# Semaphore counting for the last polar iteration in a chunk-parallel recurrent attention plus FFN layer

A Trainium2 kernel in raw Bass, reviewed for correctness before it was run.

## The reference

~~~python
import numpy as np
import jax
import jax.numpy as jnp
def _softmax(x, axis=-1):
    return jax.nn.softmax(x, axis=axis)
def _gelu(x):
    return jax.nn.gelu(x, approximate=True)
def _silu(x):
    return jax.nn.silu(x)
def _sigmoid(x):
    return jax.nn.sigmoid(x)
def _layernorm(x, axis=-1, eps=1e-05):
    m = jnp.mean(x, axis=axis, keepdims=True)
    v = jnp.var(x, axis=axis, keepdims=True)
    return (x - m) / jnp.sqrt(v + eps)
def _scatter_add(tgt, idx, src, axis=0):
    return tgt.at[idx].add(src)
def _segment_sum(src, seg, n):
    return jax.ops.segment_sum(src, seg, n)
kernel_name = 'mk_prb_d1_jaxref_r8_68d156'
def setup_inputs(seed: int=0):
    np.random.seed(seed)
    _w = jnp.asarray
    def _L0_attn_setup():
        import jax, jax.numpy as jnp
        import numpy as np
        EPS = 1e-06
        def rms(z):
            return z / jnp.sqrt(jnp.mean(z * z, axis=-1, keepdims=True) + EPS)
        def polar_orthogonal(W, iters=12):
            X = W / (jnp.linalg.norm(W) + 1e-08)
            def body(X, _):
                Xn = 1.5 * X - 0.5 * (X @ X.T @ X)
                return (Xn, None)
            X, _ = jax.lax.scan(body, X, None, length=iters)
            return X
        def _reference_tuple_inner(x, Wq, Wv, Wc, identity, W_lh, W_rh):
            B, T, C = x.shape
            O_lh = polar_orthogonal(W_lh)
            O_rh = polar_orthogonal(W_rh)
            q = jnp.einsum('btc,dc->btd', x, Wq)
            v = jnp.einsum('btc,dc->btd', x, Wv)
            def step(h, q_t):
                h_new = rms(h @ O_lh.T + q_t @ O_rh.T)
                return (h_new, h_new)
            h0 = jnp.broadcast_to(identity, (B, C))
            _, qs = jax.lax.scan(step, h0, jnp.swapaxes(q, 0, 1))
            qs = jnp.swapaxes(qs, 0, 1)
            Y = jnp.einsum('btc,dc->btd', qs * v, Wc)
            return (Y, qs)
        key = jax.random.key(seed)
        ks = jax.random.split(key, 8)
        B, T, C = (4, 512, 128)
        s = 1.0 / np.sqrt(C)
        x = jax.random.normal(ks[0], (B, T, C), dtype=jnp.float32)
        Wq = jax.random.normal(ks[1], (C, C), dtype=jnp.float32) * s
        Wv = jax.random.normal(ks[2], (C, C), dtype=jnp.float32) * s
        Wc = jax.random.normal(ks[3], (C, C), dtype=jnp.float32) * s
        identity = jax.random.uniform(ks[4], (C,), dtype=jnp.float32)
        W_lh = jax.random.normal(ks[5], (C, C), dtype=jnp.float32) * s
        W_rh = jax.random.normal(ks[6], (C, C), dtype=jnp.float32) * s
        return {'x': x, 'Wq': Wq, 'Wv': Wv, 'Wc': Wc, 'identity': identity, 'W_lh': W_lh, 'W_rh': W_rh}
    _L0_attn_in = _L0_attn_setup()
    def _L0_ffn_setup():
        import jax, jax.numpy as jnp
        import numpy as np
        INPUT_SIZE = 128
        OUTPUT_SIZE = 128
        key = jax.random.key(seed)
        kx, kt, kp, ktn, kpn = jax.random.split(key, 5)
        x = jax.random.normal(kx, (8, 256, INPUT_SIZE), dtype=jnp.float32)
        theta = jax.random.normal(kt, (INPUT_SIZE, OUTPUT_SIZE), dtype=jnp.float32) * 0.02
        phi = jax.random.normal(kp, (INPUT_SIZE, OUTPUT_SIZE), dtype=jnp.float32) * 0.02
        theta_noise = jax.random.normal(ktn, (INPUT_SIZE, OUTPUT_SIZE), dtype=jnp.float32) * 0.01
        phi_noise = jax.random.normal(kpn, (INPUT_SIZE, OUTPUT_SIZE), dtype=jnp.float32) * 0.01
        return {'x': x, 'theta': theta, 'phi': phi, 'theta_noise': theta_noise, 'phi_noise': phi_noise}
    _L0_ffn_in = _L0_ffn_setup()
    _d = {'L0_attn_x': _L0_attn_in['x'], 'L0_attn_Wq': _L0_attn_in['Wq'], 'L0_attn_Wv': _L0_attn_in['Wv'], 'L0_attn_Wc': _L0_attn_in['Wc'], 'L0_attn_identity': _L0_attn_in['identity'], 'L0_attn_W_lh': _L0_attn_in['W_lh'], 'L0_attn_W_rh': _L0_attn_in['W_rh'], 'L0_ffn_theta': _L0_ffn_in['theta'], 'L0_ffn_phi': _L0_ffn_in['phi'], 'L0_ffn_theta_noise': _L0_ffn_in['theta_noise'], 'L0_ffn_phi_noise': _L0_ffn_in['phi_noise']}
    _x0 = _d['L0_attn_x']
    _d['L0_attn_x'] = jax.random.normal(jax.random.fold_in(jax.random.key(seed), 1), (8, 512, 128), dtype=_x0.dtype)
    del _x0
    return _d
def reference(L0_attn_x, L0_attn_Wq, L0_attn_Wv, L0_attn_Wc, L0_attn_identity, L0_attn_W_lh, L0_attn_W_rh, L0_ffn_theta, L0_ffn_phi, L0_ffn_theta_noise, L0_ffn_phi_noise):
    def _L0_attn_ref(x, Wq, Wv, Wc, identity, W_lh, W_rh):
        import jax, jax.numpy as jnp
        import numpy as np
        EPS = 1e-06
        def rms(z):
            return z / jnp.sqrt(jnp.mean(z * z, axis=-1, keepdims=True) + EPS)
        def polar_orthogonal(W, iters=12):
            X = W / (jnp.linalg.norm(W) + 1e-08)
            def body(X, _):
                Xn = 1.5 * X - 0.5 * (X @ X.T @ X)
                return (Xn, None)
            X, _ = jax.lax.scan(body, X, None, length=iters)
            return X
        def _reference_tuple_inner(x, Wq, Wv, Wc, identity, W_lh, W_rh):
            B, T, C = x.shape
            O_lh = polar_orthogonal(W_lh)
            O_rh = polar_orthogonal(W_rh)
            q = jnp.einsum('btc,dc->btd', x, Wq)
            v = jnp.einsum('btc,dc->btd', x, Wv)
            def step(h, q_t):
                h_new = rms(h @ O_lh.T + q_t @ O_rh.T)
                return (h_new, h_new)
            h0 = jnp.broadcast_to(identity, (B, C))
            _, qs = jax.lax.scan(step, h0, jnp.swapaxes(q, 0, 1))
            qs = jnp.swapaxes(qs, 0, 1)
            Y = jnp.einsum('btc,dc->btd', qs * v, Wc)
            return (Y, qs)
        return _reference_tuple_inner(x, Wq, Wv, Wc, identity, W_lh, W_rh)[0]
    def _L0_ffn_ref(x, theta, phi, theta_noise, phi_noise):
        import jax, jax.numpy as jnp
        import numpy as np
        INPUT_SIZE = 128
        OUTPUT_SIZE = 128
        real = jnp.einsum('bti,io->bto', x, jnp.cos(theta + theta_noise))
        imag = jnp.einsum('bti,io->bto', x, jnp.sin(phi + phi_noise))
        return jnp.sqrt(real * real + imag * imag)
    x = L0_attn_x
    xn = _layernorm(x, axis=-1)
    x = x + _L0_attn_ref(xn, L0_attn_Wq, L0_attn_Wv, L0_attn_Wc, L0_attn_identity, L0_attn_W_lh, L0_attn_W_rh) + _L0_ffn_ref(xn, L0_ffn_theta, L0_ffn_phi, L0_ffn_theta_noise, L0_ffn_phi_noise)
    return x
_drawn_inputs = setup_inputs
def setup_inputs(seed=0):
    import zlib
    import numpy as np
    out = dict(_drawn_inputs(seed))
    spreads = {}
    factors = {'L0_attn_identity': 4.661, 'L0_ffn_theta': 8.0, 'L0_ffn_theta_noise': 8.0}
    for name, (base, spread) in spreads.items():
        noise = np.random.default_rng([zlib.crc32(name.encode()), seed]).standard_normal(out[name].shape)
        drawn = base * np.exp(spread * noise) if base else spread * noise
        out[name] = jnp.asarray(drawn.astype(out[name].dtype))
    for name, factor in factors.items():
        out[name] = (out[name] * factor).astype(out[name].dtype)
    return out
~~~

## The kernel before

This version failed with a semaphore race:

~~~text
SemaphoreRace: DVE (I-2569) waits for semaphore $118 next_done >= 46, which can be met by PE (I-4259) (incremented it to 45), PE (I-4260) (incremented it to 46) and also by PE (I-4259) (incremented it to 45), PE (I-4260) (incremented it to 46), PE (I-4263) (incremented it to 47), PE (I-4264) (incremented it to 48): on hardware the wait may pass after either.
~~~

~~~python
from contextlib import ExitStack
import math
import concourse.bass as bass
from concourse import mybir
ALU = mybir.AluOpType
ACT = mybir.ActivationFunctionType
F32 = mybir.dt.float32
I32 = mybir.dt.int32
AX = mybir.AxisListType
LN_EPS = 1e-5
RMS_EPS = 1e-6
NORM_EPS = 1e-8
POLAR_ITERS = 12
STEPS = 16
WARM = 4
TOL = 4e-6
TWO_PI_A = 6.28125
TWO_PI_B = 0.0019350051879882812
TWO_PI_C = 2.0 * math.pi - TWO_PI_A - TWO_PI_B
ROUND = 12582912.0
SIN_MAX = 3.1415925
SIN_ITERS = 2
LN_ITER = 1
def bass_layer(nc, x, Wq, Wv, Wc, identity, W_lh, W_rh, theta, phi, theta_noise, phi_noise, out):
    B, T, C = x.shape
    P = C
    NCHUNK = T // STEPS
    GROUPS = B * NCHUNK // P
    GB = B // GROUPS
    TILES = GROUPS * STEPS
    GW = GROUPS * P
    BANK = 512
    BT = BANK // P
    BATCHES = TILES // BT
    XQ = 4
    QS = STEPS // XQ
    FFN_PASSES = 2
    FC = P // FFN_PASSES
    assert P == 128 and GROUPS == 2 and GB * NCHUNK == P and WARM == FFN_PASSES + 2
    ctx = ExitStack()
    with ctx:
        def sb(name, shape, dt=F32):
            return ctx.enter_context(nc.sbuf_tensor(name, shape, dt))
        def sem(name):
            return ctx.enter_context(nc.semaphore(name))
        bank = [ctx.enter_context(nc.psum_tensor(f"bank{i}", [P, BANK], F32)) for i in range(8)]
        X = sb("X", [P, GROUPS, STEPS, C])
        XN = sb("XN", [P, GROUPS, STEPS, C])
        XF = sb("XF", [P, GROUPS, STEPS, C])
        OUT = sb("OUT", [P, GROUPS, STEPS, C])
        XNT = sb("XNT", [P, STEPS * GW])
        UT = sb("UT", [P, STEPS * GW])
        VT = sb("VT", [P, STEPS * GW])
        WT = sb("WT", [P, STEPS * GW])
        RT = sb("RT", [P, STEPS * GW])
        EDGE = [sb(f"EDGE{g}", [P, GB, NCHUNK + 1]) for g in range(GROUPS)]
        EDGE_RI = [sb(f"EDGE_RI{g}", [P, GB, NCHUNK + 1]) for g in range(GROUPS)]
        START = [sb(f"START{g}", [P, P]) for g in range(GROUPS)]
        SQ = [sb(f"SQ{g}", [P, P]) for g in range(GROUPS)]
        MIX = [sb(f"MIX{g}", [P, P]) for g in range(GROUPS)]
        Q = [sb(f"Q{g}", [P, P]) for g in range(GROUPS)]
        DIFF = [sb(f"DIFF{g}", [P, P]) for g in range(GROUPS)]
        STATS = sb("STATS", [P, TILES, 6])
        MV = sb("MV", [P, TILES, 2])
        SD = sb("SD", [P, TILES])
        RSTD = sb("RSTD", [P, TILES])
        WQ = sb("WQ", [P, P])
        WV = sb("WV", [P, P])
        WC = sb("WC", [P, P])
        WVT = sb("WVT", [P, P])
        WCT = sb("WCT", [P, P])
        MT = sb("MT", [P, P])
        WP = [sb(f"WP{m}", [P, P]) for m in range(2)]
        PX = [sb(f"PX{m}", [P, P]) for m in range(2)]
        PXT = [[sb(f"PXT{m}_{par}", [P, P]) for m in range(2)] for par in range(2)]
        PP = [sb(f"PP{m}", [P, P]) for m in range(2)]
        SSW = sb("SSW", [P, 2])
        NRM = sb("NRM", [P, 2])
        NRE = sb("NRE", [P, 2])
        NRI = sb("NRI", [P, 2])
        H0 = sb("H0", [P, 1])
        IDENT = sb("IDENT", [P, P])
        IDENT15 = sb("IDENT15", [P, P])
        ONES_WIDE = sb("ONES_WIDE", [P, BANK])
        ONES = ONES_WIDE[:, 0:P]
        MEAN = sb("MEAN", [P, P])
        EPS_MEAN = sb("EPS_MEAN", [P, P])
        EPS_LN = sb("EPS_LN", [P, 1])
        ANG = sb("ANG", [P, 2, P])
        NOISE = sb("NOISE", [P, 2, P])
        TURN = sb("TURN", [P, 2, P])
        CS = sb("CS", [P, FFN_PASSES, 2, FC])
        FSQ = sb("FSQ", [P, 2, 2 * FC])
        FS = sb("FS", [P, 2, FC])
        FR = sb("FR", [P, 2, FC])
        PV = sb("PV", [P, 2, P])
        RINV = sb("RINV", [P, TILES])
        SAME = sb("SAME", [P, GROUPS])
        SAMES = sb("SAMES", [1, GROUPS])
        FLAG = sb("FLAG", [1, 2], I32)
        x_view = x.rearrange("(g b) (k j) c -> g (b k) j c", g=GROUPS, j=STEPS)
        out_view = out.rearrange("(g b) (k j) c -> g (b k) j c", g=GROUPS, j=STEPS)
        names = """wp_loaded w_loaded h0_loaded ang_loaded ones_ready consts_ready ident_ready id15_ready
            polar_ss polar_tot polar_nrm polar_inv polar_nre wp_transposed w_transposed wt_copied
            gram_done pp_done next_done px_copied pxt_copied
            stats_done mv_done sd_done rstd_done xn_done xt_done xt_copied mt_done mt_copied
            u_done u_copied_act u_copied_dve v_done v_copied ang_sum turn_a turn_b turn_c turn_d cs_done
            ffn_done ffn_sq ffn_sum ffn_root xf_done h0_placed edge_init start_saved
            pv_done rt_done rinv_done y_done out_done
            same_e same_d same_q same_done same_tot same_row flag_ready stored""".split()
        S = {n: sem(n) for n in names}
        x_loaded = [sem(f"x_loaded{q}") for q in range(XQ)]
        w_ready = [sem(f"w_ready{g}") for g in range(GROUPS)]
        y_ready = [sem(f"y_ready{g}") for g in range(GROUPS)]
        m_ready = [sem(f"m_ready{g}") for g in range(GROUPS)]
        sq_ready = [sem(f"sq_ready{g}") for g in range(GROUPS)]
        q_ready = [sem(f"q_ready{g}") for g in range(GROUPS)]
        s_ready = [sem(f"s_ready{g}") for g in range(GROUPS)]
        r_ready = [sem(f"r_ready{g}") for g in range(GROUPS)]
        ri_ready = [sem(f"ri_ready{g}") for g in range(GROUPS)]
        OT = PXT[POLAR_ITERS % 2]
        GRAM, NEXT, NEXTT, PRE = bank[0:2], bank[2:4], bank[4:6], bank[6:8]
        Y, SUM, SIDE, ROW_R = bank[0:2], bank[2:4], bank[4:6], bank[6:8]
        def cols(j, g):
            return slice(j * GW + g * P, j * GW + (g + 1) * P)
        def split(ap):
            return ap.rearrange("p (b k) -> p b k", b=GB)
        def edge_new(buf):
            return buf[:, :, 1:NCHUNK + 1]
        def edge_old(buf):
            return buf[:, :, 0:NCHUNK]
        def state(j, g):
            return edge_new(EDGE[g]) if j == STEPS - 1 else split(WT[:, cols(j, g)])
        LAGS = 4
        def slots():
            for n in range(TILES + LAGS):
                yield n, *divmod(n, GROUPS)
        def passes(eng, one_pass):
            with eng.Fori(0, FFN_PASSES) as p:
                one_pass(p, "ffn", 0)
            one_pass(FFN_PASSES, "v", 0)
            one_pass(WARM - 1, "out", 0)
        def more_passes(eng, one_pass):
            eng.wait_ge(S["flag_ready"], 1)
            more = eng.value_load(FLAG[0:1, 0:1], min_val=0, max_val=1)
            with eng.If(more > 0):
                with eng.Fori(WARM, NCHUNK - 1) as p:
                    one_pass(p, "", 0)
                one_pass(NCHUNK - 1, "out", 1)
            eng.end_ifs()
        block = ctx.enter_context(nc.Block())
        @block.sync
        def _(sp):
            sp.dma_start(WP[0][:, :], W_lh).then_inc(S["wp_loaded"], 16)
            for q in range(XQ):
                for g in range(GROUPS):
                    sp.dma_start(X[:, g, q * QS:(q + 1) * QS, :],
                                 x_view[g, :, q * QS:(q + 1) * QS, :]).then_inc(x_loaded[q], 16)
                if q == 0:
                    for src, dst in ((Wv, WV), (Wc, WC), (Wq, WQ)):
                        sp.dma_start(dst[:, :], src).then_inc(S["w_loaded"], 16)
            def store(t):
                for j in range(QS, STEPS + 1, QS):
                    sp.wait_ge(S["out_done"], t * TILES + j * GROUPS)
                    for g in range(GROUPS):
                        sp.dma_start(out_view[g, :, j - QS:j, :],
                                     OUT[:, g, j - QS:j, :]).then_inc(S["stored"], 16)
                sp.wait_ge(S["stored"], 16 * (t + 1) * XQ * GROUPS)
            store(0)
            sp.wait_ge(S["flag_ready"], 1)
            more = sp.value_load(FLAG[0:1, 0:1], min_val=0, max_val=1)
            with sp.If(more > 0):
                store(1)
            sp.end_ifs()
        @block.gpsimd
        def _(pool):
            pool.memset(IDENT[:, :], 0.0).then_inc(S["ident_ready"], 1)
            pool.wait_ge(S["ident_ready"], 1)
            pool.affine_select(out=IDENT[:, :], in_=IDENT[:, :], compare_op=ALU.not_equal, fill=1.0, base=0,
                               pattern=[[-1, P]], channel_multiplier=1).then_inc(S["ident_ready"], 1)
            for b in range(BATCHES):
                pool.wait_ge(S["rstd_done"], b + 1)
                for t in range(b * BT, (b + 1) * BT):
                    j, g = divmod(t, GROUPS)
                    pool.tensor_scalar(XN[:, g, j, :], X[:, g, j, :], MV[:, t, 0:1], RSTD[:, t:t + 1],
                                       ALU.subtract, ALU.mult).then_inc(S["xn_done"], 1)
            def one_pass(p, side, again):
                for g in range(GROUPS):
                    pool.wait_ge(ri_ready[g], p + 1)
                    pool.tensor_tensor(split(START[g][:, :]), edge_new(EDGE[g]), edge_new(EDGE_RI[g]),
                                       ALU.mult).then_inc(S["start_saved"], 1)
                for n, j, g in slots():
                    if side == "out" and n < TILES:
                        pool.wait_ge(w_ready[g], p * STEPS + j + 1)
                        if again * TILES + n >= 2:
                            pool.wait_ge(S["y_done"], again * TILES + n - 1)
                        pool.tensor_tensor(split(PV[:, n % 2, :]), split(VT[:, cols(j, g)]), state(j, g),
                                           ALU.mult).then_inc(S["pv_done"], 1)
                    if j < STEPS - 1:
                        pool.wait_ge(r_ready[g], p * STEPS + j + 1)
                        pool.tensor_tensor(Q[g][:, :], RT[:, cols(j, g)], RT[:, cols(j, g)],
                                           ALU.mult).then_inc(q_ready[g], 1)
                    m = n - 3
                    if side == "ffn" and 0 <= m < TILES:
                        pool.wait_ge(S["ffn_root"], p * TILES + m + 1)
                        mj, mg = divmod(m, GROUPS)
                        pool.tensor_tensor(XF[:, mg, mj, bass.ds(p * FC, FC)], X[:, mg, mj, bass.ds(p * FC, FC)],
                                           FR[:, m % 2, :], ALU.add).then_inc(S["xf_done"], 1)
            pool.wait_ge(S["edge_init"], 2 * GROUPS)
            passes(pool, one_pass)
            more_passes(pool, one_pass)
        @block.scalar
        def _(act):
            act.dma_start(WP[1][:, :], W_rh).then_inc(S["wp_loaded"], 16)
            for src, dst in ((theta, ANG[:, 0, :]), (phi, ANG[:, 1, :]),
                             (theta_noise, NOISE[:, 0, :]), (phi_noise, NOISE[:, 1, :])):
                act.dma_start(dst, src).then_inc(S["ang_loaded"], 16)
            act.dma_start(H0[:, :], identity.rearrange("(c a) -> c a", a=1)).then_inc(S["h0_loaded"], 16)
            act.wait_ge(S["polar_tot"], 1)
            act.activation(NRM[:, :], PRE[0][:, 0:2], ACT.Sqrt).then_inc(S["polar_nrm"], 1)
            act.wait_ge(S["turn_d"], 1)
            for a in range(2):
                act.activation(CS[:, :, a, :], ANG[:, a, :].rearrange("p (h c) -> p h c", h=FFN_PASSES),
                               ACT.Sin).then_inc(S["cs_done"], 1)
            for it in range(SIN_ITERS, POLAR_ITERS + 2):
                b = it - LN_ITER - 1
                if 0 <= b < BATCHES:
                    act.wait_ge(S["mv_done"], (b + 1) * BT)
                    act.activation(SD[:, b * BT:(b + 1) * BT], MV[:, b * BT:(b + 1) * BT, 1:2], ACT.Sqrt,
                                   bias=EPS_LN[:, :]).then_inc(S["sd_done"], 1)
                if it < POLAR_ITERS - 1:
                    for m in range(2):
                        act.wait_ge(S["next_done"], it * 4 + 2 * m + 1)
                        act.copy(PX[m][:, :], NEXT[m][:, 0:P]).then_inc(S["px_copied"], 1)
                b = it - LN_ITER - 3
                if 0 <= b < BATCHES:
                    act.wait_ge(S["xt_done"], b + 1)
                    act.copy(XNT[:, b * BANK:(b + 1) * BANK], PRE[b % 2][:, :]).then_inc(S["xt_copied"], 1)
            for i in range(0, BATCHES, 2):
                act.wait_ge(S["u_done"], i + 1)
                act.copy(UT[:, i * BANK:(i + 1) * BANK], bank[4 + i % 4][:, :]).then_inc(S["u_copied_act"], 1)
            def one_pass(p, side, again):
                for n, j, g in slots():
                    if n < TILES:
                        act.wait_ge(w_ready[g], p * STEPS + j + 1)
                        act.activation(split(SQ[g][:, :]), state(j, g), ACT.Square).then_inc(sq_ready[g], 1)
                    m = n - 1
                    if side == "ffn" and 0 <= m < TILES:
                        act.wait_ge(S["ffn_done"], p * TILES + m + 1)
                        if m >= 2:
                            act.wait_ge(S["ffn_sum"], p * TILES + m - 1)
                        act.activation(FSQ[:, m % 2, :], SIDE[m % 2][:, 0:2 * FC], ACT.Square).then_inc(S["ffn_sq"], 1)
                    if side == "v" and 0 <= m < TILES:
                        act.wait_ge(S["v_done"], m + 1)
                        act.copy(VT[:, m * P:(m + 1) * P], SIDE[m % 2][:, 0:P]).then_inc(S["v_copied"], 1)
                    m = n - 2
                    if side == "ffn" and 0 <= m < TILES:
                        act.wait_ge(S["ffn_sum"], p * TILES + m + 1)
                        if m >= 2:
                            act.wait_ge(S["xf_done"], p * TILES + m - 1)
                        act.activation(FR[:, m % 2, :], FS[:, m % 2, :], ACT.Sqrt).then_inc(S["ffn_root"], 1)
                    if n < TILES:
                        act.wait_ge(s_ready[g], p * STEPS + j + 1)
                        act.activation(RT[:, cols(j, g)], SUM[g][:, 0:P], ACT.Sqrt).then_inc(r_ready[g], 1)
            passes(act, one_pass)
            more_passes(act, one_pass)
        @block.vector
        def _(dve):
            dve.memset(ONES_WIDE[:, :], 1.0).then_inc(S["ones_ready"], 1)
            dve.memset(MEAN[:, :], 1.0 / C).then_inc(S["consts_ready"], 1)
            dve.memset(EPS_MEAN[:, :], RMS_EPS / C).then_inc(S["consts_ready"], 1)
            dve.memset(EPS_LN[:, :], LN_EPS).then_inc(S["consts_ready"], 1)
            for g in range(GROUPS):
                dve.memset(EDGE[g][:, :, :], 0.0).then_inc(S["edge_init"], 1)
                dve.memset(EDGE_RI[g][:, :, :], 1.0).then_inc(S["edge_init"], 1)
            dve.wait_ge(S["ident_ready"], 2)
            dve.tensor_scalar(IDENT15[:, :], IDENT[:, :], 1.5, None, ALU.mult).then_inc(S["id15_ready"], 1)
            dve.wait_ge(S["wp_loaded"], 2 * 16)
            for m in range(2):
                dve.tensor_tensor_reduce(out=PP[m][:, :], in0=WP[m][:, :], in1=WP[m][:, :], scale=1.0, scalar=0.0,
                                         op0=ALU.mult, op1=ALU.add,
                                         accum_out=SSW[:, m:m + 1]).then_inc(S["polar_ss"], 1)
            dve.wait_ge(S["polar_nrm"], 1)
            dve.tensor_scalar(NRE[:, :], NRM[:, :], NORM_EPS, None, ALU.add).then_inc(S["polar_nre"], 1)
            dve.wait_ge(S["polar_nre"], 1)
            dve.reciprocal(NRI[:, :], NRE[:, :]).then_inc(S["polar_inv"], 1)
            dve.wait_ge(S["polar_inv"], 1)
            dve.wait_ge(S["wp_transposed"], 1)
            for m in range(2):
                dve.tensor_scalar(PX[m][:, :], WP[m][:, :], NRI[:, m:m + 1], None,
                                  ALU.mult).then_inc(S["px_copied"], 1)
            for m in range(2):
                dve.tensor_scalar(PXT[0][m][:, :], PRE[1][:, m * P:(m + 1) * P], NRI[:, m:m + 1], None,
                                  ALU.mult).then_inc(S["pxt_copied"], 1)
            def angles_sum():
                dve.wait_ge(S["ang_loaded"], 4 * 16)
                dve.tensor_tensor(ANG[:, :, :], ANG[:, :, :], NOISE[:, :, :], ALU.add).then_inc(S["ang_sum"], 1)
                dve.wait_ge(S["ang_sum"], 1)
                dve.tensor_scalar(ANG[:, 0, :], ANG[:, 0, :], math.pi / 2, None, ALU.add).then_inc(S["ang_sum"], 1)
                dve.wait_ge(S["ang_sum"], 2)
                dve.tensor_scalar(TURN[:, :, :], ANG[:, :, :], 0.5 / math.pi, ROUND, ALU.mult,
                                  ALU.add).then_inc(S["turn_a"], 1)
            def angles_turns():
                dve.wait_ge(S["turn_a"], 1)
                dve.tensor_scalar(TURN[:, :, :], TURN[:, :, :], ROUND, None, ALU.subtract).then_inc(S["turn_b"], 1)
                dve.wait_ge(S["turn_b"], 1)
                for n, part in enumerate((TWO_PI_A, TWO_PI_B, TWO_PI_C)):
                    dve.scalar_tensor_tensor(out=ANG[:, :, :], in0=TURN[:, :, :], scalar=-part, in1=ANG[:, :, :],
                                             op0=ALU.mult, op1=ALU.add).then_inc(S["turn_c"], 1)
                    dve.wait_ge(S["turn_c"], n + 1)
                dve.tensor_scalar(ANG[:, :, :], ANG[:, :, :], SIN_MAX, -SIN_MAX, ALU.min,
                                  ALU.max).then_inc(S["turn_d"], 1)
            def place_h0():
                dve.wait_ge(S["h0_loaded"], 16)
                dve.wait_ge(S["edge_init"], 2 * GROUPS)
                for g in range(GROUPS):
                    dve.tensor_scalar(EDGE[g][:, :, 0:1], EDGE[g][:, :, 0:1], H0[:, 0:1], None,
                                      ALU.add).then_inc(S["h0_placed"], 1)
                    dve.wait_ge(S["h0_placed"], g + 1)
                    dve.sem_inc(ri_ready[g], 1)
            def weights_transposed():
                dve.wait_ge(S["w_transposed"], 1)
                dve.tensor_copy(WVT[:, :], PRE[1][:, 2 * P:3 * P]).then_inc(S["wt_copied"], 1)
                dve.tensor_copy(WCT[:, :], PRE[1][:, 3 * P:4 * P]).then_inc(S["wt_copied"], 1)
            def row_stats(b, half):
                if 0 <= b < BATCHES:
                    dve.wait_ge(x_loaded[b * BT // GROUPS // QS], 16 * GROUPS)
                    for t in range(b * BT + half * BT // 2, b * BT + (half + 1) * BT // 2):
                        j, g = divmod(t, GROUPS)
                        dve.bn_stats(STATS[:, t, :], X[:, g, j, :]).then_inc(S["stats_done"], 1)
            def row_mean_var(b):
                if 0 <= b < BATCHES:
                    for t in range(b * BT, (b + 1) * BT):
                        dve.wait_ge(S["stats_done"], t + 1)
                        dve.bn_aggr(MV[:, t, :], STATS[:, t, :]).then_inc(S["mv_done"], 1)
            def row_rstd(b):
                if 0 <= b < BATCHES:
                    dve.wait_ge(S["sd_done"], b + 1)
                    dve.reciprocal(RSTD[:, b * BT:(b + 1) * BT],
                                   SD[:, b * BT:(b + 1) * BT]).then_inc(S["rstd_done"], 1)
            dve.wait_ge(S["id15_ready"], 1)
            for it in range(POLAR_ITERS):
                for m in range(2):
                    dve.wait_ge(S["gram_done"], it * 2 + m + 1)
                    dve.scalar_tensor_tensor(out=PP[m][:, :], in0=GRAM[m][:, 0:P], scalar=-0.5,
                                             in1=IDENT15[:, :], op0=ALU.mult, op1=ALU.add).then_inc(S["pp_done"], 1)
                if it == 0:
                    angles_sum()
                if it == 1:
                    weights_transposed()
                row_mean_var(it - LN_ITER - 1)
                row_stats(it - LN_ITER, 0)
                for m in range(2):
                    if it < SIN_ITERS:
                        dve.wait_ge(S["next_done"], it * 4 + 2 * m + 1)
                        dve.tensor_copy(PX[m][:, :], NEXT[m][:, 0:P]).then_inc(S["px_copied"], 1)
                    dve.wait_ge(S["next_done"], it * 4 + 2 * m + 2)
                    dve.tensor_copy(PXT[(it + 1) % 2][m][:, :], NEXTT[m][:, 0:P]).then_inc(S["pxt_copied"], 1)
                if it == 0:
                    angles_turns()
                if it == 1:
                    place_h0()
                row_rstd(it - LN_ITER - 1)
                row_stats(it - LN_ITER, 1)
            dve.wait_ge(S["mt_done"], 1)
            dve.tensor_copy(MT[:, :], GRAM[0][:, 0:P]).then_inc(S["mt_copied"], 1)
            for i in range(1, BATCHES, 2):
                dve.wait_ge(S["u_done"], i + 1)
                dve.tensor_copy(UT[:, i * BANK:(i + 1) * BANK], bank[4 + i % 4][:, :]).then_inc(S["u_copied_dve"], 1)
            def one_pass(p, side, again):
                for n, j, g in slots():
                    i = p * STEPS + j
                    if n < TILES and j == 0:
                        dve.wait_ge(ri_ready[g], p + 1)
                        dve.wait_ge(y_ready[g], i + 1)
                        dve.tensor_tensor(split(MIX[g][:, :]), split(Y[g][:, 0:P]), edge_old(EDGE_RI[g]),
                                          ALU.mult).then_inc(m_ready[g], 1)
                        dve.wait_ge(m_ready[g], i + 1)
                        dve.tensor_tensor(WT[:, cols(j, g)], MIX[g][:, :], UT[:, cols(j, g)],
                                          ALU.add).then_inc(w_ready[g], 1)
                    elif n < TILES:
                        dve.wait_ge(r_ready[g], i)
                        dve.tensor_tensor(MIX[g][:, :], UT[:, cols(j, g)], RT[:, cols(j - 1, g)],
                                          ALU.mult).then_inc(m_ready[g], 1)
                        dve.wait_ge(y_ready[g], i + 1)
                        dve.wait_ge(m_ready[g], i + 1)
                        if j == STEPS - 1:
                            dve.wait_ge(S["start_saved"], (p + 1) * GROUPS)
                        dve.tensor_tensor(state(j, g), split(MIX[g][:, :]), split(Y[g][:, 0:P]),
                                          ALU.add).then_inc(w_ready[g], 1)
                    m = n - 2
                    if side == "ffn" and 0 <= m < TILES:
                        dve.wait_ge(S["ffn_sq"], p * TILES + m + 1)
                        if m >= 2:
                            dve.wait_ge(S["ffn_root"], p * TILES + m - 1)
                        dve.tensor_tensor(FS[:, m % 2, :], FSQ[:, m % 2, 0:FC], FSQ[:, m % 2, FC:2 * FC],
                                          ALU.add).then_inc(S["ffn_sum"], 1)
                    m = n - 3
                    if side == "out" and 0 <= m < TILES:
                        base = again * TILES
                        mj, mg = divmod(m, GROUPS)
                        dve.wait_ge(S["rinv_done"], base + m + 1)
                        dve.wait_ge(S["y_done"], base + m + 1)
                        dve.scalar_tensor_tensor(out=OUT[:, mg, mj, :], in0=SIDE[m % 2][:, 0:P],
                                                 scalar=RINV[:, m:m + 1], in1=XF[:, mg, mj, :],
                                                 op0=ALU.mult, op1=ALU.add).then_inc(S["out_done"], 1)
                    m = n - 2
                    if side == "out" and 0 <= m < TILES:
                        dve.wait_ge(S["rt_done"], again * TILES + m + 1)
                        dve.reciprocal(RINV[:, m:m + 1], ROW_R[m % 2][:, 0:1]).then_inc(S["rinv_done"], 1)
                    if j == STEPS - 1:
                        dve.wait_ge(r_ready[g], i + 1)
                        dve.reciprocal(edge_new(EDGE_RI[g]), split(RT[:, cols(j, g)])).then_inc(ri_ready[g], 1)
            dve.wait_ge(S["u_copied_act"], BATCHES // 2)
            dve.wait_ge(S["u_copied_dve"], BATCHES // 2)
            passes(dve, one_pass)
            for g in range(GROUPS):
                dve.wait_ge(ri_ready[g], WARM + 1)
                dve.tensor_tensor(split(DIFF[g][:, :]), edge_new(EDGE[g]), edge_new(EDGE_RI[g]),
                                  ALU.mult).then_inc(S["same_e"], 1)
            for g in range(GROUPS):
                dve.wait_ge(S["same_e"], g + 1)
                dve.tensor_tensor(DIFF[g][:, :], DIFF[g][:, :], START[g][:, :], ALU.subtract).then_inc(S["same_d"], 1)
            for g in range(GROUPS):
                dve.wait_ge(S["same_d"], g + 1)
                dve.tensor_tensor(DIFF[g][:, :], DIFF[g][:, :], DIFF[g][:, :], ALU.mult).then_inc(S["same_q"], 1)
            for g in range(GROUPS):
                dve.wait_ge(S["same_q"], g + 1)
                dve.tensor_scalar(DIFF[g][:, :], DIFF[g][:, :], TOL * TOL, None, ALU.is_le, ALU.add,
                                  accum_out=SAME[:, g:g + 1]).then_inc(S["same_done"], 1)
            dve.wait_ge(S["same_tot"], 1)
            dve.tensor_copy(SAMES[:, :], SUM[1][0:1, 0:GROUPS]).then_inc(S["same_row"], 1)
            dve.wait_ge(S["same_row"], 1)
            dve.tensor_tensor(SAMES[:, 0:1], SAMES[:, 0:1], SAMES[:, 1:2], ALU.add).then_inc(S["same_row"], 1)
            dve.wait_ge(S["same_row"], 2)
            dve.tensor_scalar(FLAG[:, 0:1], SAMES[:, 0:1], GROUPS * P * P - 0.5, None,
                              ALU.is_lt).then_inc(S["flag_ready"], 1)
            dve.wait_ge(S["stored"], 16 * XQ * GROUPS)
            more_passes(dve, one_pass)
        @block.tensor
        def _(pe):
            def keep_warm(n):
                for _ in range(n):
                    pe.matmul(bank[0][:, :], ONES_WIDE[:, 0:P], ONES_WIDE[:, :], start=True, stop=True)
            pe.wait_ge(S["ones_ready"], 1)
            keep_warm(3)
            pe.wait_ge(S["polar_ss"], 2)
            pe.matmul(PRE[0][:, 0:2], ONES[:, :], SSW[:, :], start=True, stop=True).then_inc(S["polar_tot"], 1)
            pe.wait_ge(S["ident_ready"], 2)
            for m in range(2):
                last = pe.transpose(PRE[1][:, m * P:(m + 1) * P], WP[m][:, :], IDENT[:, :])
            last.then_inc(S["wp_transposed"], 1)
            keep_warm(1)
            def transpose_tiles(b, half):
                if not 0 <= b < BATCHES:
                    return
                if b < 2:
                    pe.wait_ge(S["polar_nrm"], 1)
                    pe.wait_ge(S["wt_copied"], 2)
                else:
                    pe.wait_ge(S["xt_copied"], b - 1)
                for k in range(half * BT // 2, (half + 1) * BT // 2):
                    j, g = divmod(b * BT + k, GROUPS)
                    pe.wait_ge(S["xn_done"], b * BT + k + 1)
                    last = pe.transpose(PRE[b % 2][:, k * P:(k + 1) * P], XN[:, g, j, :], IDENT[:, :])
                if half:
                    last.then_inc(S["xt_done"], 1)
            for it in range(POLAR_ITERS):
                for m in range(2):
                    pe.wait_ge(S["px_copied"], it * 2 + m + 1)
                    pe.matmul(GRAM[m][:, 0:P], PX[m][:, :], PX[m][:, :], start=True,
                              stop=True).then_inc(S["gram_done"], 1)
                if it == 1:
                    pe.wait_ge(S["w_loaded"], 3 * 16)
                    pe.wait_ge(S["pxt_copied"], 2)
                    for i, w in enumerate((WV, WC)):
                        last = pe.transpose(PRE[1][:, (2 + i) * P:(3 + i) * P], w[:, :], IDENT[:, :])
                    last.then_inc(S["w_transposed"], 1)
                transpose_tiles(it - LN_ITER - 2, 0)
                for m in range(2):
                    pe.wait_ge(S["pxt_copied"], it * 2 + m + 1)
                    pe.wait_ge(S["pp_done"], it * 2 + m + 1)
                    if it < POLAR_ITERS - 1:
                        pe.matmul(NEXT[m][:, 0:P], PXT[it % 2][m][:, :], PP[m][:, :], start=True,
                                  stop=True).then_inc(S["next_done"], 1)
                    else:
                        pe.sem_inc(S["next_done"], 1)
                    pe.matmul(NEXTT[m][:, 0:P], PP[m][:, :], PXT[it % 2][m][:, :], start=True,
                              stop=True).then_inc(S["next_done"], 1)
                transpose_tiles(it - LN_ITER - 2, 1)
            pe.wait_ge(S["pxt_copied"], POLAR_ITERS * 2 + 2)
            pe.matmul(GRAM[0][:, 0:P], WQ[:, :], OT[1][:, :], start=True, stop=True).then_inc(S["mt_done"], 1)
            for b in range(POLAR_ITERS - LN_ITER - 2, BATCHES):
                transpose_tiles(b, 0)
                transpose_tiles(b, 1)
            pe.wait_ge(S["mt_copied"], 1)
            pe.wait_ge(S["xt_copied"], BATCHES)
            for i in range(BATCHES):
                if i >= 4:
                    pe.wait_ge(S["u_copied_dve"] if i % 2 else S["u_copied_act"], i // 2 - 1)
                pe.matmul(bank[4 + i % 4][:, :], MT[:, :], XNT[:, i * BANK:(i + 1) * BANK], start=True,
                          stop=True).then_inc(S["u_done"], 1)
            pe.wait_ge(S["h0_placed"], GROUPS)
            for g in range(GROUPS):
                pe.matmul(split(Y[g][:, 0:P]), OT[0][:, :], edge_old(EDGE[g]), start=True,
                          stop=True).then_inc(y_ready[g], 1)
            pe.wait_ge(S["cs_done"], 2)
            pe.wait_ge(S["u_copied_act"], BATCHES // 2)
            pe.wait_ge(S["u_copied_dve"], BATCHES // 2)
            def one_pass(p, side, again):
                for n, j, g in slots():
                    if n < TILES:
                        pe.wait_ge(w_ready[g], p * STEPS + j + 1)
                        w = edge_old(EDGE[g]) if j == STEPS - 1 else state(j, g)
                        pe.matmul(split(Y[g][:, 0:P]), OT[0][:, :], w, start=True,
                                  stop=True).then_inc(y_ready[g], 1)
                        if j:
                            pe.wait_ge(q_ready[g], p * (STEPS - 1) + j)
                        q = Q[g][:, :] if j else ONES
                        pe.matmul(SUM[g][:, 0:P], EPS_MEAN[:, :], q, start=True, stop=False)
                        pe.wait_ge(sq_ready[g], p * STEPS + j + 1)
                        pe.matmul(SUM[g][:, 0:P], MEAN[:, :], SQ[g][:, :], start=False,
                                  stop=True).then_inc(s_ready[g], 1)
                        if side == "ffn":
                            if n >= 2:
                                pe.wait_ge(S["ffn_sq"], p * TILES + n - 1)
                            pe.matmul(SIDE[n % 2][:, 0:2 * FC].rearrange("r (h a c) -> r h a c", h=1, a=2),
                                      XNT[:, cols(j, g)], CS[:, bass.ds(p, 1), :, :],
                                      start=True, stop=True).then_inc(S["ffn_done"], 1)
                        if side == "v":
                            if n >= 2:
                                pe.wait_ge(S["v_copied"], n - 1)
                            pe.matmul(SIDE[n % 2][:, 0:P], WVT[:, :], XNT[:, cols(j, g)],
                                      start=True, stop=True).then_inc(S["v_done"], 1)
                    m = n - 1
                    if side == "out" and 0 <= m < TILES:
                        base = again * TILES
                        mj, mg = divmod(m, GROUPS)
                        pe.wait_ge(r_ready[mg], p * STEPS + mj + 1)
                        if base + m >= 2:
                            pe.wait_ge(S["rinv_done"], base + m - 1)
                        pe.matmul(ROW_R[m % 2][:, 0:1], RT[0:1, cols(mj, mg)], ONES_WIDE[0:1, 0:1],
                                  start=True, stop=True).then_inc(S["rt_done"], 1)
                        pe.wait_ge(S["pv_done"], base + m + 1)
                        if base + m >= 2:
                            pe.wait_ge(S["out_done"], base + m - 1)
                        pe.matmul(SIDE[m % 2][:, 0:P], PV[:, m % 2, :], WCT[:, :],
                                  start=True, stop=True).then_inc(S["y_done"], 1)
            passes(pe, one_pass)
            pe.wait_ge(S["same_done"], GROUPS)
            pe.matmul(SUM[1][:, 0:GROUPS], ONES[:, :], SAME[:, :], start=True, stop=True).then_inc(S["same_tot"], 1)
            more_passes(pe, one_pass)
_INS = ['L0_attn_x', 'L0_attn_Wq', 'L0_attn_Wv', 'L0_attn_Wc', 'L0_attn_identity', 'L0_attn_W_lh', 'L0_attn_W_rh',
        'L0_ffn_theta', 'L0_ffn_phi', 'L0_ffn_theta_noise', 'L0_ffn_phi_noise']
_OUTS = [((8, 512, 128), 'float32')]
def kernel(**inputs):
    import numpy as _np
    import concourse.bacc as _bacc
    from concourse import mybir as _mybir
    from concourse.bass_utils import run_bass_kernel_spmd as _run
    nc = _bacc.Bacc("TRN2", target_bir_lowering=False, num_devices=1)
    arrays, args = {}, []
    for name in _INS:
        a = _np.ascontiguousarray(inputs[name])
        arrays[f"in_{name}_dram"] = a
        args.append(nc.dram_tensor(f"in_{name}_dram", a.shape, _mybir.dt.from_np(a.dtype), kind="ExternalInput").ap())
    for i, (shape, dtype) in enumerate(_OUTS):
        dt = _mybir.dt.from_np(_np.dtype(dtype))
        args.append(nc.dram_tensor(f"out_{i}_dram", shape, dt, kind="ExternalOutput").ap())
    bass_layer(nc, *args)
    r = _run(nc, [arrays], core_ids=[0])
    return r.results[0]["out_0_dram"]
~~~

## The change

The last Newton–Schulz iteration needs only the transposed iterate, so the NEXT product is left out there. The earlier version kept the `next_done` count level with a bare semaphore increment on the tensor queue. This version drops that filler, so every `next_done` increment comes from a matmul completion, and gives the vector engine's last-iteration waits their own thresholds. The rest of the layer is unchanged: layernorm, chunked recurrence with a convergence flag, two-pass FFN, output projection and stores.

~~~diff
--- before.py
+++ after.py
@@ -353,9 +353,10 @@
                 for m in range(2):
                     if it < SIN_ITERS:
                         dve.wait_ge(S["next_done"], it * 4 + 2 * m + 1)
                         dve.tensor_copy(PX[m][:, :], NEXT[m][:, 0:P]).then_inc(S["px_copied"], 1)
-                    dve.wait_ge(S["next_done"], it * 4 + 2 * m + 2)
+                    last = it == POLAR_ITERS - 1
+                    dve.wait_ge(S["next_done"], it * 4 + (m + 1 if last else 2 * m + 2))
                     dve.tensor_copy(PXT[(it + 1) % 2][m][:, :], NEXTT[m][:, 0:P]).then_inc(S["pxt_copied"], 1)
                 if it == 0:
                     angles_turns()
                 if it == 1:
@@ -482,10 +483,8 @@
                     pe.wait_ge(S["pp_done"], it * 2 + m + 1)
                     if it < POLAR_ITERS - 1:
                         pe.matmul(NEXT[m][:, 0:P], PXT[it % 2][m][:, :], PP[m][:, :], start=True,
                                   stop=True).then_inc(S["next_done"], 1)
-                    else:
-                        pe.sem_inc(S["next_done"], 1)
                     pe.matmul(NEXTT[m][:, 0:P], PP[m][:, :], PXT[it % 2][m][:, :], start=True,
                               stop=True).then_inc(S["next_done"], 1)
                 transpose_tiles(it - LN_ITER - 2, 1)
             pe.wait_ge(S["pxt_copied"], POLAR_ITERS * 2 + 2)
~~~

## The check

The check is the build for the chip, then a run in the instruction-level simulator with its race detector on. The run must end, and the outputs must be finite and agree with the reference within bounds. The ways it can end:

A. it passes
B. a data race: two accesses to the same memory (SBUF, PSUM or DRAM) that nothing orders, a PSUM bank conflict among them
C. a semaphore race: a wait that different increments can meet, or an increment or clear that is not ordered with a wait and can change what the wait sees
D. deadlock or hang: instructions wait on each other for ever, whether the build finds the cycle, the simulator stops, or the run times out
E. NaN or inf turns up in an output or on the way
F. wrong values: finite, but they differ from the reference by more than the check allows
G. a read of memory that was never written or still holds another tile's data, or an access out of bounds
H. the build refuses the kernel: no space, an operand or instruction that the hardware rules do not allow, or a check of the builder such as low-precision accumulation
I. the chip stops the program with an error

## The review, before the run

**The changed count.** Iterations 0 to 10 give four matmul increments each, so `next_done` stands at 44. The last iteration gives two, 45 and 46, from NEXTT[0] and NEXTT[1]. The vector engine waits for `it * 4 + (m + 1 ...)`, which is 45 and then 46. ScalarE waits only under `it < POLAR_ITERS - 1`, at most 40 + 3 = 43. Every increment is now a PE matmul and completes in order, so the reported ambiguity is gone. The name `last` in the vector function collides with nothing.

**Polar buffers.**
- `pxt_copied` ends at 2 + 24 = 26, which PE awaits before the MT product.
- `px_copied` ends at 2 + 4 + 18 = 24, which the last GRAM needs.
- NEXT banks 2 and 3 are last read at iteration 10, before they become SUM.
- NEXTT and PRE are drained before the U products reuse banks 4 to 7.

**Other mixed increments.** `ri_ready` takes one `sem_inc` and then reciprocal increments. Each reciprocal follows `start_saved`, so it cannot meet an earlier Pool wait. Waits on DMA counts always ask for the full sum.

**Recurrence.**
- Y, SUM, SQ, Q, WT, RT and EDGE are ordered by `w_ready`, `y_ready`, `q_ready`, `s_ready`, `r_ready` and `start_saved`.
- `q_ready` counts 15 per pass against waits of `p * (STEPS - 1) + j`.
- `y_ready` starts one ahead, as required.
- The output pass uses `base + m >= 2` correctly across a repeat.

**FFN ring buffers at the boundary from pass 0 to pass 1.** All have two slots, and their reuse waits are skipped for `m < 2`, so another chain must cover the wrap.
- SIDE and FSQ: DVE finishes all FS adds of pass 0 before its first `w_ready` of pass 1, and PE and ACT wait on that. Safe.
- FS: DVE's first FS write of pass 1 follows `r_ready` from ACT in pass 1, after ACT's last root. Safe.
- FR is written by ACT and read by Pool. In pass 0, Pool reads `FR[:, 0, :]` for m = 30 at its slot 33. The strongest wait of ACT on Pool in pass 0 is at m = 31, `xf_done >= 30`, which covers tiles 0 to 29 only.

In pass 1, ACT writes `FR[:, 0, :]` for m = 0 at slot 2, with `if m >= 2: act.wait_ge(S["xf_done"], ...)` skipped. Its earlier waits there are on `w_ready`, `ffn_done`, `ffn_sum` and the `s_ready` of slots 0 and 1.
- DVE before that point waits on `ri_ready` (its own), `r_ready`, `y_ready`, `m_ready` and `ffn_sq`. Its `start_saved` wait comes only at j = 15.
- PE in slots 0 and 1 has j = 0, so `if j: pe.wait_ge(q_ready[g], ...)` is skipped. Its last `q_ready` waits in pass 0 reach Pool's slots 28 and 29.

No chain therefore leads from Pool's tile-30 read to ACT's overwrite. Slot 3, m = 1, is covered: ACT has by then waited for the slot-2 `s_ready`, which follows Pool's pass-1 Q. Only FR slot 0 is open. `eng.Fori` is a per-engine loop and shows no barrier.

In practice Pool reads early and values would be right, but a happens-before detector should report this write-after-read. The earlier failure lay in the polar phase, so it does not show that the passes were ever checked.

**Numerics and space.** The unnormalised state, `EPS_MEAN` with Q, and the late 1/r agree with the reference. A step contracts by roughly 0.7, so four passes of 16 steps suffice, and the flag covers the rest. SBUF use is about 172 KiB per partition. FLAG and SAME are written before they are read.

**Least trust:** the FR ring across the two FFN passes, between ScalarE and GpSimd.

A 0.34, B 0.53, C 0.05, D 0.02, E 0.01, F 0.02, G 0.01, H 0.01, I 0.01

Forecast: B

## The result

The version failed with a data race.

~~~text
RaceCondition: Single-core race (core 0)
WRITE(FR) without proper synchronization with prior op READ(FR) which is Pool instruction #102, but this WRITE is only synchronized with Pool instructions through #101.
Prior Instruction I-620 :  PL TensorTensor out=[dt.float32@XF_set:R[Pool_tmp_627][[4096, 128], [1, 64]]] in=[dt.float32@X_set:R[Pool_tmp_625][[4096, 128], [1, 64]], dt.float32@FR_set:[[128, 128], [1, 64]]] op=AluOpType.add  update:S[xf_done]++1
Current Instruction I-1265 : ACT Activation wait:S[ffn_sum]>=R[Activation_tmp_1250] out=[dt.float32@FR_set:[[128, 128], [1, 64]]] in=[dt.float32@FS_set:[[128, 128], [1, 64]], 0, 1, 0] func=ActivationFunctionType.Sqrt  update:S[ffn_root]++1
~~~

## The repair

A later version passed the same check. Against the failing version:

~~~diff
--- before.py
+++ after.py
@@ -132,6 +132,7 @@
         def state(j, g):
             return edge_new(EDGE[g]) if j == STEPS - 1 else split(WT[:, cols(j, g)])
         LAGS = 4
+        TWO = 2
         def slots():
             for n in range(TILES + LAGS):
                 yield n, *divmod(n, GROUPS)
@@ -174,6 +175,7 @@
             sp.end_ifs()
         @block.gpsimd
         def _(pool):
+            pool.sem_inc(S["xf_done"], TWO)
             pool.memset(IDENT[:, :], 0.0).then_inc(S["ident_ready"], 1)
             pool.wait_ge(S["ident_ready"], 1)
             pool.affine_select(out=IDENT[:, :], in_=IDENT[:, :], compare_op=ALU.not_equal, fill=1.0, base=0,
@@ -202,7 +204,7 @@
                                            ALU.mult).then_inc(q_ready[g], 1)
                     m = n - 3
                     if side == "ffn" and 0 <= m < TILES:
-                        pool.wait_ge(S["ffn_root"], p * TILES + m + 1)
+                        pool.wait_ge(S["ffn_root"], p * TILES + m + 1 + TWO)
                         mj, mg = divmod(m, GROUPS)
                         pool.tensor_tensor(XF[:, mg, mj, bass.ds(p * FC, FC)], X[:, mg, mj, bass.ds(p * FC, FC)],
                                            FR[:, m % 2, :], ALU.add).then_inc(S["xf_done"], 1)
@@ -212,6 +214,8 @@
         @block.scalar
         def _(act):
             act.dma_start(WP[1][:, :], W_rh).then_inc(S["wp_loaded"], 16)
+            act.sem_inc(S["ffn_sq"], TWO)
+            act.sem_inc(S["ffn_root"], TWO)
             for src, dst in ((theta, ANG[:, 0, :]), (phi, ANG[:, 1, :]),
                              (theta_noise, NOISE[:, 0, :]), (phi_noise, NOISE[:, 1, :])):
                 act.dma_start(dst, src).then_inc(S["ang_loaded"], 16)
@@ -247,17 +251,15 @@
                     m = n - 1
                     if side == "ffn" and 0 <= m < TILES:
                         act.wait_ge(S["ffn_done"], p * TILES + m + 1)
-                        if m >= 2:
-                            act.wait_ge(S["ffn_sum"], p * TILES + m - 1)
+                        act.wait_ge(S["ffn_sum"], p * TILES + m + 1)
                         act.activation(FSQ[:, m % 2, :], SIDE[m % 2][:, 0:2 * FC], ACT.Square).then_inc(S["ffn_sq"], 1)
                     if side == "v" and 0 <= m < TILES:
                         act.wait_ge(S["v_done"], m + 1)
                         act.copy(VT[:, m * P:(m + 1) * P], SIDE[m % 2][:, 0:P]).then_inc(S["v_copied"], 1)
                     m = n - 2
                     if side == "ffn" and 0 <= m < TILES:
-                        act.wait_ge(S["ffn_sum"], p * TILES + m + 1)
-                        if m >= 2:
-                            act.wait_ge(S["xf_done"], p * TILES + m - 1)
+                        act.wait_ge(S["ffn_sum"], p * TILES + m + 1 + TWO)
+                        act.wait_ge(S["xf_done"], p * TILES + m + 1)
                         act.activation(FR[:, m % 2, :], FS[:, m % 2, :], ACT.Sqrt).then_inc(S["ffn_root"], 1)
                     if n < TILES:
                         act.wait_ge(s_ready[g], p * STEPS + j + 1)
@@ -267,6 +269,7 @@
         @block.vector
         def _(dve):
             dve.memset(ONES_WIDE[:, :], 1.0).then_inc(S["ones_ready"], 1)
+            dve.sem_inc(S["ffn_sum"], TWO)
             dve.memset(MEAN[:, :], 1.0 / C).then_inc(S["consts_ready"], 1)
             dve.memset(EPS_MEAN[:, :], RMS_EPS / C).then_inc(S["consts_ready"], 1)
             dve.memset(EPS_LN[:, :], LN_EPS).then_inc(S["consts_ready"], 1)
@@ -391,9 +394,8 @@
                                           ALU.add).then_inc(w_ready[g], 1)
                     m = n - 2
                     if side == "ffn" and 0 <= m < TILES:
-                        dve.wait_ge(S["ffn_sq"], p * TILES + m + 1)
-                        if m >= 2:
-                            dve.wait_ge(S["ffn_root"], p * TILES + m - 1)
+                        dve.wait_ge(S["ffn_sq"], p * TILES + m + 1 + TWO)
+                        dve.wait_ge(S["ffn_root"], p * TILES + m + 1)
                         dve.tensor_tensor(FS[:, m % 2, :], FSQ[:, m % 2, 0:FC], FSQ[:, m % 2, FC:2 * FC],
                                           ALU.add).then_inc(S["ffn_sum"], 1)
                     m = n - 3
@@ -521,14 +523,15 @@
                         pe.matmul(SUM[g][:, 0:P], MEAN[:, :], SQ[g][:, :], start=False,
                                   stop=True).then_inc(s_ready[g], 1)
                         if side == "ffn":
-                            if n >= 2:
-                                pe.wait_ge(S["ffn_sq"], p * TILES + n - 1)
+                            pe.wait_ge(S["ffn_sq"], p * TILES + n + 1)
                             pe.matmul(SIDE[n % 2][:, 0:2 * FC].rearrange("r (h a c) -> r h a c", h=1, a=2),
                                       XNT[:, cols(j, g)], CS[:, bass.ds(p, 1), :, :],
                                       start=True, stop=True).then_inc(S["ffn_done"], 1)
                         if side == "v":
                             if n >= 2:
                                 pe.wait_ge(S["v_copied"], n - 1)
+                            else:
+                                pe.wait_ge(S["ffn_sq"], FFN_PASSES * TILES + TWO)
                             pe.matmul(SIDE[n % 2][:, 0:P], WVT[:, :], XNT[:, cols(j, g)],
                                       start=True, stop=True).then_inc(S["v_done"], 1)
                     m = n - 1
@@ -543,6 +546,8 @@
                         pe.wait_ge(S["pv_done"], base + m + 1)
                         if base + m >= 2:
                             pe.wait_ge(S["out_done"], base + m - 1)
+                        else:
+                            pe.wait_ge(S["v_copied"], TILES)
                         pe.matmul(SIDE[m % 2][:, 0:P], PV[:, m % 2, :], WCT[:, :],
                                   start=True, stop=True).then_inc(S["y_done"], 1)
             passes(pe, one_pass)
~~~

## Which parts matter

Each of these was run through the same check:

- only the part of the repair at lines 135 to 135 (from `def slots():`) of the failing version: failed with a data race, as before
- the repair without its part at lines 177 to 205 (from `pool.memset(IDENT[:, :], 0.0).then_inc(S["ident_ready"], 1)`) of the failing version: deadlocked ("DeadlockException: Deadlock detected! / simulate(): machine quiescent with 15 timeline(s) still parked — deadlock: /   core 0 I-1272: parked on SemWait { wait: SyncWait { sync_type: semaphore, id: 145, ant_name: Some("xf_done"), wait_mode: sem_ge_reg, wait_value: None, wait_reg: Some("Activation_tmp_1252") }, receive_overhead_ns: 8 }")
- the repair without its part at lines 215 to 251 (from `for src, dst in ((theta, ANG[:, 0, :]), (phi, ANG[:, 1, :]),`) of the failing version: deadlocked ("DeadlockException: Deadlock detected! / simulate(): machine quiescent with 8 timeline(s) still parked — deadlock: /   core 0 I-1254: parked on SemWait { wait: SyncWait { sync_type: semaphore, id: 141, ant_name: Some("ffn_done"), wait_mode: sem_ge_reg, wait_value: None, wait_reg: Some("Activation_tmp_1251") }, receive_overhead_ns: 8 }")
- the repair without its part at lines 258 to 270 (from `act.wait_ge(S["ffn_sum"], p * TILES + m + 1)`) of the failing version: deadlocked ("DeadlockException: Deadlock detected! / simulate(): machine quiescent with 12 timeline(s) still parked — deadlock: /   core 0 I-1257: parked on SemWait { wait: SyncWait { sync_type: semaphore, id: 143, ant_name: Some("ffn_sum"), wait_mode: sem_ge_reg, wait_value: None, wait_reg: Some("Activation_tmp_1253") }, receive_overhead_ns: 8 }")
- the repair without its part at lines 394 to 525 (from `dve.wait_ge(S["ffn_sq"], p * TILES + m + 1)`) of the failing version: failed with a data race ("RaceCondition: Single-core race (core 0) / READ(FSQ) without proper synchronization with prior op WRITE(FSQ) which is Activation instruction #51, but this READ is only synchronized with Activation instructions through #49. / Prior Instruction I-1257 : ACT Activation wait:S[ffn_sum]>=R[Activation_tmp_1253] out=[dt.float32@FSQ_set:[[256, 128], [1, 128]]] in=[dt.float32@bank4_set:[[512, 128], [1, 128]], 0, 1, 0] func=ActivationFunctionType.Square  update:S[ffn_sq]++1")
- the repair without its part at lines 532 to 546 (from `pe.matmul(SIDE[n % 2][:, 0:P], WVT[:, :], XNT[:, cols(j, g)],`) of the failing version: passed the check

## Why

The fault is in lines the change did not touch. The two-slot ring FR is written by ScalarE (`FR[:, m % 2, :]`, `ffn_root`) and read by GpSimd (`xf_done`). ScalarE's reuse wait is guarded:

`if m >= 2:`
`act.wait_ge(S["xf_done"], p * TILES + m - 1)`

The guard is right for pass 0, where tiles 0 and 1 find an unused slot. But `one_pass` runs twice under `eng.Fori(0, FFN_PASSES)`, and at the start of pass 1 the slots still belong to tiles 30 and 31 of pass 0.

With `TILES` = 32, ScalarE's last wait in pass 0 is at m = 31: `xf_done` >= 30, so tiles 0 to 29 have been read. In slot 2 of pass 1 it writes `FR[:, 0, :]` for m = 0 with no wait on GpSimd, while GpSimd reads tile 30 from that slot in its slot 33 of pass 0.

No other chain reaches that read. PE skips its `q_ready` wait at j = 0. DVE's `start_saved` wait comes only at j = 15. ScalarE's slot-2 `s_ready` wait stands after the FR write.

The message fits. GpSimd's counted work is 2 + 32 instructions before the passes. Pass 0 adds 2 start products, 30 Q products (slots 0 to 29) and 32 XF adds. Tiles 29 and 30 are the 96th and 97th, adjacent because the Q products stop after slot 29. The tool's #101 and #102 are adjacent too, each 5 higher; what else the tool counts is not shown.

The cure is `pool.sem_inc(S["xf_done"], TWO)` together with the unguarded `act.wait_ge(S["xf_done"], p * TILES + m + 1)`. At p = 0, m = 0 the wait needs 1, which the prime gives. At p = 1, m = 0 it needs 33, that is 31 real increments: tile 30 has been read. For m >= 2 the condition is the old one. This orders the accesses; it does not merely quiet the detector. All `xf_done` increments come from GpSimd.

What the part runs decide:

- `TWO = 2` alone changes nothing: the race remains.
- Without the part at 532 to 546 the check passes, so the extra PE waits in the "v" and "out" passes are not needed for it.
- Without the GpSimd part, ScalarE's `xf_done` wait (slot 2) stands before its `r_ready` increment of that slot. GpSimd's slot-2 Q wait on `r_ready` stands before its first `xf_done` increment in slot 3. Each waits for the other.
- Without the part at 215 to 251 (the ScalarE primes and the changed FSQ reuse wait), PE's `ffn_sq` >= 1 (slot 0) stands before its `ffn_done` increment. ScalarE's `ffn_done` >= 1 (slot 1) stands before its first `ffn_sq` increment. Each waits for the other.
- Without the part at 258 to 270, ScalarE's `ffn_sum` >= 1 (slot 1) stands before its first Square into FSQ. DVE's first FS add stands behind `ffn_sq` >= 3, where the primes give 2 and that Square the third. Each waits for the other.
- Without the part at 394 to 525, the primes satisfy DVE's unshifted `ffn_sq` waits for tiles 0 and 1 of pass 0, so DVE's FSQ read is not ordered after ScalarE's write.

These last four runs show that primes and shifted thresholds must go together. They do not show that the FSQ, FS or SIDE rings were faulty; the code orders those through `w_ready` and `r_ready`. Changing only `xf_done` and its wait should suffice by the arithmetic (not run).

The `next_done` edit plays no part in this race, and the earlier semaphore race did not recur in this run.

## On a chip

Harm is possible but not shown by any run: if GpSimd is late with tile 30, it adds pass 1's root instead of pass 0's, with no error from the code. The Trainium skill's architecture overview says the engines run in parallel and are ordered only by semaphores, and its SBUF page says GpSimd can be fully blocked by VectorE on the shared port. The code leaves about two pass-1 slots of slack, so the hazard may seldom show.

## The review in hindsight

The review named the fault, the buffer and the letter. The deciding step was to follow every two-slot ring across the wrap from pass 0 to pass 1, not only within a pass, and to turn the last guarded wait into a tile range: "`xf_done >= 30`, which covers tiles 0 to 29 only".

It then closed the other routes one by one: the skipped `q_ready` at j = 0, the late `start_saved`, and the `s_ready` wait after the write. It also separated slot 0 from slot 1, which the pass-1 Q already covers. The tool's synchronised-through and prior instructions are adjacent, as that reading predicts.

It rightly noted that the earlier failure in the polar phase said nothing about the passes. The statement that "In practice Pool reads early and values would be right" was not tested by any run.

## What to carry to other kernels

When a ring buffer is reused over an outer loop, a reuse wait guarded by `if m >= 2` leaves the first two tiles of every later trip without a wait of their own: check the wrap from the last tiles of one trip to the first tiles of the next. For example, find another semaphore chain that covers it, or prime the counter by the ring depth and wait on every tile. When priming, shift every wait on that semaphore: here, leaving out four of the parts, one at a time, brought three deadlocks and an unordered read. A failure early in a program does not show that later phases are sound.
